# A change to a kernel

A Trainium2 kernel in Tile for eight cores. Each change is traced through the code before it is run; then its result is given, and at the end why.

## The inputs

From the reference program:

~~~python
kernel_name = 'mk_audio_tower_d1_tok_aud1d768_r4_af593a'
~~~

The reference program's inputs, by name, type and shape, before any split over the cores:

~~~text
x: bfloat16 [4, 120000]
L0_tok_cw0: bfloat16 [128, 1, 10]
L0_tok_cb0: bfloat16 [128]
L0_tok_gw0: bfloat16 [128]
L0_tok_gb0: bfloat16 [128]
L0_tok_cw1: bfloat16 [128, 128, 3]
L0_tok_cb1: bfloat16 [128]
L0_tok_gw1: bfloat16 [128]
L0_tok_gb1: bfloat16 [128]
L0_tok_cw2: bfloat16 [128, 128, 3]
L0_tok_cb2: bfloat16 [128]
L0_tok_gw2: bfloat16 [128]
L0_tok_gb2: bfloat16 [128]
L0_tok_cw3: bfloat16 [128, 128, 3]
L0_tok_cb3: bfloat16 [128]
L0_tok_gw3: bfloat16 [128]
L0_tok_gb3: bfloat16 [128]
L0_tok_cw4: bfloat16 [128, 128, 3]
L0_tok_cb4: bfloat16 [128]
L0_tok_gw4: bfloat16 [128]
L0_tok_gb4: bfloat16 [128]
L0_tok_cw5: bfloat16 [128, 128, 2]
L0_tok_cb5: bfloat16 [128]
L0_tok_gw5: bfloat16 [128]
L0_tok_gb5: bfloat16 [128]
L0_tok_pw: bfloat16 [192, 128]
L0_tok_pb: bfloat16 [192]
L0_attn_W_Q: bfloat16 [12, 192, 64]
L0_attn_b_Q: bfloat16 [12, 64]
L0_attn_W_K: bfloat16 [12, 192, 64]
L0_attn_b_K: bfloat16 [12, 64]
L0_attn_W_V: bfloat16 [12, 192, 64]
L0_attn_b_V: bfloat16 [12, 64]
L0_attn_W_O: bfloat16 [12, 64, 192]
L0_attn_b_O: bfloat16 [192]
L0_ffn_gate_w: bfloat16 [192, 8]
L0_ffn_gate_b: bfloat16 [8]
L0_ffn_w1: bfloat16 [8, 192, 768]
L0_ffn_b1: bfloat16 [8, 768]
L0_ffn_w2: bfloat16 [8, 768, 192]
L0_ffn_b2: bfloat16 [8, 192]
~~~

## The kernel

This version passes the check below. Parts that the changes do not touch are left out, as marked.

~~~python
import numpy as np
from concourse import mybir, bass
from concourse.libnrt import PhysicalAddress, get_dma_mask_from_physical
from concourse.replica_groups import logical_to_physical_core_id
F32 = mybir.dt.float32
BF = mybir.dt.bfloat16
F16 = mybir.dt.float16
I32 = mybir.dt.int32
ACT = mybir.ActivationFunctionType
ALU = mybir.AluOpType
AX = mybir.AxisListType.X
G8 = [list(range(8))]
T_L = [23999, 11999, 5999, 2999, 1499, 749]
C_L = [96, 48, 24, 12, 6, 3]
EPS = 1e-5
F_L = [1.0] + [125.0 * C_L[L] / T_L[L] for L in range(1, 5)] + [1.0]
P = 126
NB = 10
NF = 7
def input_shard_spec():
    return {
        "x": (("core_a", "core_b"), None),
        "L0_attn_W_Q": ("hbm", None, None),
        "L0_attn_b_Q": ("hbm", None),
        "L0_attn_W_K": ("hbm", None, None),
        "L0_attn_b_K": ("hbm", None),
        "L0_attn_W_V": ("hbm", None, None),
        "L0_attn_b_V": ("hbm", None),
        "L0_attn_W_O": ("hbm", None, None),
    }
def bf16(a):
    import ml_dtypes
    return np.ascontiguousarray(a).astype(ml_dtypes.bfloat16)
def f32(a):
    return np.ascontiguousarray(a).astype(np.float32)
class Pack:
    def __init__(self):
        self.parts, self.at, self.w = [], {}, 0
    def add(self, name, a):
        b = np.zeros((128, a.shape[1]))
        b[: a.shape[0]] = a
        self.at[name] = (self.w, a.shape[0], a.shape[1])
        self.parts.append(b)
        self.w += a.shape[1]
    def array(self):
        return np.concatenate(self.parts, 1)
def _ov(x, off, n, w):
    a = x[0:1, 0:w]
    return bass.AP(a.tensor, off, [[480, n], [1, w]])
def arms(tc, nc, send):
    for arm in tc.SwitchCoreId([mybir.EngineType.Pool]):
        lg = arm.logical
        r = lg % 8
        def route(t):
            ph = logical_to_physical_core_id((lg - r + t) % 128, arm.node_id_4, trn_type="TRN2")
            mask = get_dma_mask_from_physical(arm.pa.phys, ph)
            return PhysicalAddress.from_phys(ph), [e for e in range(16) if mask >> e & 1]
        def phys(t):
            return logical_to_physical_core_id((lg - r + t) % 128, arm.node_id_4, trn_type="TRN2")
        route.total = lambda: sum(bin(get_dma_mask_from_physical(phys(t), phys(0)) & 0xFFFF).count("1") for t in range(8))
        send(r, route)
def push(cc, sem, dst, src, route, t, engines=None):
    pa, eng = route(t)
    if engines is not None:
        eng = [e for e in eng if e in engines] if not isinstance(engines, int) else eng[:engines]
    cc.remote_dma(dst, src, remote_sem=sem, pid=pa.pnc, routing_id=pa.rid,
                  dma_engine_mask=sum(1 << e for e in eng))
def kernel(tc, ins, outs):
# ... lines 69 to 71 left out
    V, S, T, Q = nc.vector, nc.scalar, nc.tensor, nc.gpsimd
# ... lines 73 to 101 left out
    cf.add("nf", np.tile(-np.array(F_L[1:])[None], (128, 1)))
    cf.add("epf", np.tile(np.array([EPS / (2 * F_L[L]) for L in range(1, 5)] + [EPS])[None], (128, 1)))
    cft = nc.inline_tensor(f32(cf.array()), "cft")
    cg = Pack()
    cg.add("k128", np.tile(np.tile(128.0 * np.arange(3), 8)[None], (128, 1)))
# ... lines 107 to 109 left out
    cg.add("m24", np.tile(m24.reshape(1, 192), (128, 1)))
    cg.add("b7", np.tile(np.repeat(128.0 * np.arange(NB), 7)[None], (128, 1)))
    cg.add("ioc", np.arange(128)[:, None] + 128.0 * np.arange(NB)[None])
    cg.add("e8", np.tile(8.0 - np.arange(8)[None], (128, 1)))
    cgt = nc.inline_tensor(f32(cg.array()), "cgt")
    iott = nc.inline_tensor(np.tile(np.arange(NB * 128)[None], (125, 1)).astype(np.float16), "iott")
# ... lines 116 to 129 left out
    es = contextlib.ExitStack()
    with es:
        sb = es.enter_context(tc.sbuf_pool(name="sb", bufs=1))
        wk = es.enter_context(tc.sbuf_pool(name="wk", bufs=2))
        pm = es.enter_context(tc.psum_pool(name="pm", bufs=1))
        st_r = {L: sb.tile([128, 2], F32, name=f"str{L}") for L in (1, 2, 3, 4)}
        Y4 = sb.tile([128, 2, 6 * P], BF, name="Y4")
        prt_r = sb.tile([125, 3, 192], BF, name="prtr")
        fin = sb.tile([125, 8, 576], BF, name="fin")
        cwx = sb.tile([128, 13], BF, name="cwx")
        for k, n in enumerate(("cb", "gw", "gb")):
            nc.gpsimd.dma_start(out=cwx[:, 10 + k:11 + k], in_=ins[f"L0_tok_{n}0"][:].unsqueeze(1))
        cwp = sb.tile([128, 4, 128], BF, name="cwp")
        Q.memset(cwp[:], 0.0)
        XA = sb.tile([128, 512], BF, name="XA")
        XB = sb.tile([128, 512], BF, name="XB")
        uc = sb.tile([3, 10], BF, name="uc")
        wz = sb.tile([128, 512], BF, name="wz")
        ones16 = sb.tile([128, 128], BF, name="ones16")
# ... lines 149 to 153 left out
        epst = sb.tile([128, 1], F32, name="epst")
        Q.memset(epst[:], EPS)
        wrm = sb.tile([1, 2], F32, name="warm")
# ... lines 157 to 166 left out
        c16a = sb.tile([128, ca.w], BF, name="c16a")
        nc.scalar.dma_start(out=c16a[:], in_=cat[:, :])
        nc.sync.dma_start(out=cwx[:, 0:10], in_=ins["L0_tok_cw0"][:, 0, :])
        c32 = sb.tile([128, cf.w], F32, name="c32")
# ... lines 171 to 174 left out
        for L in range(1, 6):
            k = 3 if L < 5 else 2
            cwr[L] = cv.tile([128, 128 * k], BF, name=f"cwr{L}")
        nc.sync.dma_start(out=cwr[1][:], in_=ins["L0_tok_cw1"].rearrange("o i k -> o (i k)"))
        selc = sb.tile([128, 2, P], BF, name="selc")
        nc.sync.dma_start(out=selc[:].rearrange("p a b -> p (a b)"), in_=selt[bass.ds(s_sp * 128, 128), :])
        pcc = sb.tile([128, 8], F32, name="pcc")
        nc.sync.dma_start(out=pcc[:], in_=pct[bass.ds(s_sp * 128, 128), :])
        S.activation(wrm[:, 1:2], wrm[:, 0:1], ACT.Gelu_apprx_tanh)
        prm = cv.tile([24, 128], BF, name="prm")
# ... lines 185 to 188 left out
        def K16(n):
            o, r, w = cb_.at[n]
            return c16[0:r, o:o + w]
        def K32(n):
            if n in cf.at:
                o, r, w = cf.at[n]
                return c32[0:r, o:o + w]
            o, r, w = cg.at[n]
            return c32b[0:r, o:o + w]
# ... lines 198 to 201 left out
        pw = cv.tile([96, 2, 128], BF, name="pw")
        nc.sync.dma_start(out=pw[:], in_=ins["L0_tok_pw"].rearrange("(a p) c -> p a c", p=96))
        rows = sb.tile([1, 384], BF, name="rows")
        nc.sync.dma_start(out=rows[:, 0:192], in_=ins["L0_tok_pb"][None, :])
        nc.sync.dma_start(out=rows[:, 192:384], in_=ins["L0_attn_b_O"][None, :])
        c16 = sb.tile([128, cb_.w], BF, name="c16")
        nc.sync.dma_start(out=c16[:], in_=cbt[:, :])
        iot = sb.tile([125, NB * 128], F16, name="iot")
        nc.sync.dma_start(out=iot[:], in_=iott[:, :])
        onesh = sb.tile([125, 128], F16, name="onesh")
        Q.memset(onesh[:], 1.0)
        c32b = sb.tile([128, cg.w], F32, name="c32b")
        nc.sync.dma_start(out=c32b[:], in_=cgt[:, :])
        wq = {}
        for n in "QKV":
            a = sb.tile([128, 6, 64], BF, name=f"w{n}a")
            b = sb.tile([65, 6, 64], BF, name=f"w{n}b")
            W = ins[f"L0_attn_W_{n}"]
# ... lines 220 to 224 left out
        wo = sb.tile([128, 3, 192], BF, name="wo")
        nc.sync.dma_start(out=wo[:], in_=ins["L0_attn_W_O"].rearrange("h m d -> (h m) d").rearrange("(a p) d -> p a d", p=128))
        gwr = sb.tile([128, 2, 8], BF, name="gwr")
        nc.sync.dma_start(out=gwr[:, 0, :], in_=ins["L0_ffn_gate_w"][0:128, :])
        nc.sync.dma_start(out=gwr[0:64, 1, :], in_=ins["L0_ffn_gate_w"][128:192, :])
        gbt = sb.tile([125, 8], BF, name="gbt")
        g_ = ins["L0_ffn_gate_b"][None, :]
        nc.sync.dma_start(out=gbt[:], in_=bass.AP(g_.tensor, 0, [[0, 125], [1, 8]]))
        b2t = sb.tile([8, 192], BF, name="b2t")
# ... lines 234 to 237 left out
        cwf = cv.tile([128, 13], F32, name="cwf")
        prmT = sb.tile([128, 24], F32, name="prmT")
        ngw = cv.tile([128, 6], F32, name="ngw")
        cbg = cv.tile([128, 6], F32, name="cbg")
        cb2 = cv.tile([128, 6], F32, name="cb2")
        K1c = cv.tile([128, 6], F32, name="K1c")
        def par(L, k):
            return cwf[:, 10 + k:11 + k] if L == 0 else prmT[:, 3 * L + k:3 * L + k + 1]
        pg = pm.tile([120, 126], F32, name="m")
        def mm(o, l, r, st, sp=False):
            T.matmul(o, l, r, start=st, stop=sp, skip_group_check=True)
        def warm(o, n, w=512):
            for _ in range(n):
                mm(o[:, 0:w], ones16[:], wz[:, 0:w], True, True)
        sched = es.enter_context(contextlib.ExitStack())
        sched.enter_context(tc.manual_schedule(engines={mybir.EngineType.PE}))
        pdw = pd.tile([128, 512], F32, name="pdw")
        warm(pdw, 5)
        def gram(k):
            X_ = (XA, XB)[k]
            for i in range(4):
                mm(pg[:, 0:125], X_[0:125, 120 * i:120 * i + 120], X_[0:125, 120 * i:120 * i + 125], k == 0 and i == 0)
                mm(pg[:, 125:126], X_[0:125, 120 * i:120 * i + 120], ones16[0:125, 0:1], False, k == 1 and i == 3)
        XE = [cv.tile([125, 24, 32], BF, name=f"XE{k}") for k in range(2)]
        XT = cv.tile([128, 6, P], BF, name="XT")
        def expand(k, eng):
            a = (XA, XB)[k][0:125, 0:32]
            eng(out=XE[k][:], in_=bass.AP(a.tensor, a.offset, [a.ap[0], [20, 24], [1, 32]]))
        zz = cv.tile([120, 2, 125], F32, name="zz")
        R = cv.tile([120, 11], F32, name="R")
        ucf = cv.tile([3, 11], F32, name="ucf")
        ucn = cv.tile([3, 10], F32, name="ucn")
# ... lines 270 to 276 left out
        V.tensor_tensor(out=zz[:], in0=pg[:, 0:125].unsqueeze(1).to_broadcast([120, 2, 125]), in1=Mdo, op=ALU.mult)
        V.tensor_copy(out=R[:, 10:11], in_=pg[:, 125:126])
        V.tensor_reduce(out=R[:, 0:10].rearrange("p (a b) -> p a b", a=2), in_=zz[:].rearrange("p a (j b) -> p a b j", b=5), axis=AX, op=ALU.add)
        V.tensor_copy(out=ucf[:], in_=K32("msk"))
        V.tensor_tensor(out=ucf[:, 0:10], in0=uc[:], in1=K32("msk")[:, 0:10], op=ALU.mult)
        V.tensor_scalar_mul(out=ucn[:], in0=ucf[:, 0:10], scalar1=-1.0)
        V.tensor_copy(out=cwf[:], in_=cwx[:])
        t1 = pp.tile([11, 128], BF, name="tp")
        T.transpose(t1[:], cwx[:, 0:11], ident)
        wta = cv.tile([11, 128], F32, name="wta")
        S.copy(out=wta[:], in_=t1[:])
        wc0 = cv.tile([128, 4, 128], BF, name="wc0")
        t2 = pp.tile([128, 4, 128], BF, name="tp")
        for j in range(4):
            T.transpose(t2[:, j, :], cwp[:, j, :], ident)
        S.copy(out=wc0[:], in_=t2[:])
        def windows(h):
            px = pp.tile([128, 3, P], F32, name="tp")
            for qq in range(3):
                q = 3 * h + qq
                for k in range(2):
                    l = XE[k][:, 4 * q:4 * q + 4, :].rearrange("p g s -> p (g s)")
                    T.matmul(px[:, qq, :], l, selc[0:125, k, :], start=(k == 0), stop=(k == 1))
            return px
        px0 = windows(1)
        pt1 = pm.tile([11, 11], F32, name="m")
# ... lines 303 to 307 left out
        sg = cv.tile([11, 12], F32, name="sg")
        V.tensor_tensor(out=sg[:, 0:11], in0=pt1[:], in1=K32("csm"), op=ALU.mult)
        V.tensor_scalar_mul(out=sg[:, 11:12], in0=pt1[:, 10:11], scalar1=1.0 / T_L[0])
        px1 = windows(0)
        pv = pm.tile([128, 12], F32, name="m")
        T.matmul(pv[:], wta[:], sg[:], start=True, stop=True)
        ms0 = cv.tile([128, 2], F32, name="ms0")
        jk = cv.tile([128, 11], F32, name="jk")
        V.tensor_copy(out=ms0[:, 0:1], in_=pv[:, 11:12])
        V.tensor_tensor_reduce(out=jk[:], in0=pv[:, 0:11], in1=cwf[:, 0:11], scale=1.0, scalar=EPS, op0=ALU.mult, op1=ALU.add, accum_out=ms0[:, 1:2])
        S.copy(out=XT[:, 3:6, :], in_=px0[:])
        wc = {}
        def conv_weights(L, tile):
            k = 3 if L < 5 else 2
            wc[L] = cv.tile([128, k, 128], BF, name=f"wc{L}")
            t3 = tile()
            w3 = cwr[L][:].rearrange("o (i k) -> o k i", k=k)
            for j in range(k):
                T.transpose(t3[:, j, :], w3[:, j, :], ident)
            V.tensor_copy(out=wc[L][:], in_=t3[:, 0:k, :])
        conv_weights(1, lambda: pp.tile([128, 3, 128], BF, name="tp"))
        warm(pdw, 1)
        V.tensor_scalar_mul(out=ngw[:, 0:1], in0=cwf[:, 11:12], scalar1=-1.0)
        V.tensor_tensor(out=cbg[:, 0:1], in0=cwf[:, 10:11], in1=cwf[:, 11:12], op=ALU.mult)
        pst = pm.tile([128, 2], F32, name="m")
        mm(pst[:], K32("G"), ms0[:], True, True)
        def coef(L, pst):
            msq = cv.tile([128, 1], F32, name=f"ms{L}")
            v = cv.tile([128, 1], F32, name=f"v{L}")
            t = cv.tile([128, 1], F32, name=f"t{L}")
            rs = cv.tile([128, 1], F32, name=f"rs{L}")
            A = cv.tile([128, 1], F32, name=f"A{L}")
            B = cv.tile([128, 1], F32, name=f"B{L}")
# ... lines 341 to 348 left out
        W = sb.tile([128, 8, 1920], BF, name="W")
        w1b = sb.tile([65, 8, 768], BF, name="w1b")
        Q.tensor_copy(out=W[0:1, 0, 0:1], in_=A0[0:1, :])
        Q.tensor_copy(out=w1b[0:1, 0, 0:1], in_=A0[0:1, :])
# ... lines 353 to 355 left out
        V.tensor_copy(out=XT[:, 0:3, :], in_=px1[:])
        pwT = sb.tile([128, 192], BF, name="pwT")
        def params():
            t0 = pm.tile([128, 24], BF, name="m")
            T.transpose(t0[:], prm[:], ident[0:24, 0:24])
            V.tensor_copy(out=prmT[:], in_=t0[:])
            cbs, gws = prmT[:, 3:18:3], prmT[:, 4:19:3]
            Q.tensor_tensor(out=ngw[:, 1:6], in0=gws, in1=K32("nf"), op=ALU.mult)
            Q.tensor_tensor(out=cbg[:, 1:6], in0=gws, in1=cbs, op=ALU.mult)
            Q.tensor_tensor(out=cb2[:, 1:6], in0=cbs, in1=cbs, op=ALU.add)
            Q.tensor_tensor(out=K1c[:, 1:6], in0=cbs, in1=cbs, op=ALU.mult)
            Q.tensor_tensor(out=K1c[:, 1:6], in0=K1c[:, 1:6], in1=K32("epf"), op=ALU.add)
        pwc = sb.tile([128, 192], BF, name="pwc")
        pbT = sb.tile([128, 2], F32, name="pbT")
        one32 = sb.tile([1, 1], F32, name="one32")
        Q.memset(one32[:], 1.0)
        def proj_weights():
            t4 = pm.tile([128, 192], BF, name="m")
            for a in range(2):
                T.transpose(t4[:, 96 * a:96 * a + 96], pw[:, a, :], ident[0:96, 0:96])
            V.tensor_copy(out=pwT[:], in_=t4[:])
            pmn = cv.tile([128, 1], F32, name="pmn")
            V.tensor_reduce(out=pmn[:], in_=pwT[:], axis=AX, op=ALU.add)
            V.tensor_scalar_mul(out=pmn[:], in0=pmn[:], scalar1=1.0 / 192)
            Q.tensor_scalar(out=pwc[:], in0=pwT[:], scalar1=pmn[:], scalar2=None, op0=ALU.subtract)
        pbh = cv.tile([128, 2], BF, name="pbh")
        def proj_bias():
            t5 = pm.tile([128, 2], F32, name="m")
            mm(t5[:, 0:1], rows[:, 0:128], ones16[0:1, 0:1], True)
            mm(t5[0:64, 1:2], rows[:, 128:192], ones16[0:1, 0:1], False, True)
            V.tensor_copy(out=pbh[:, 0:1], in_=t5[:, 0:1])
            V.tensor_copy(out=pbh[0:64, 1:2], in_=t5[0:64, 1:2])
        def center_bias():
            t6 = pm.tile([128, 1], F32, name="m")
            mm(t6[:], ones16[:], pbh[:, 0:1], True)
            mm(t6[:], ones16[0:64, :], pbh[0:64, 1:2], False, True)
            bmn = cv.tile([128, 1], F32, name="bmn")
            V.tensor_scalar_mul(out=bmn[:], in0=t6[:], scalar1=1.0 / 192)
            V.tensor_scalar(out=pbT[:, 0:1], in0=pbh[:, 0:1], scalar1=bmn[:], scalar2=None, op0=ALU.subtract)
            V.tensor_scalar(out=pbT[0:64, 1:2], in0=pbh[0:64, 1:2], scalar1=bmn[0:64], scalar2=None, op0=ALU.subtract)
        gwc = sb.tile([128, 2, 2, 8], BF, name="gwc")
        def gate_weights():
            g0 = pm.tile([128, 8], F32, name="m")
            mm(g0[:], ones16[:], gwr[:, 0, :], True)
            mm(g0[:], ones16[0:64, :], gwr[0:64, 1, :], False, True)
            gm = cv.tile([128, 8], F32, name="gm")
            gc = cv.tile([128, 2, 8], F32, name="gc")
            V.tensor_scalar_mul(out=gm[:], in0=g0[:], scalar1=-1.0 / 192)
            for a, n in ((0, 128), (1, 64)):
                Q.tensor_tensor(out=gc[0:n, a, :], in0=gwr[0:n, a, :], in1=gm[0:n, :], op=ALU.add)
                Q.tensor_copy(out=gwc[0:n, 0, a, :], in_=gc[0:n, a, :])
                Q.tensor_tensor(out=gc[0:n, a, :], in0=gc[0:n, a, :], in1=gwc[0:n, 0, a, :], op=ALU.subtract)
                Q.tensor_copy(out=gwc[0:n, 1, a, :], in_=gc[0:n, a, :])
        side = {3: params}
        for L in range(2, 4):
            side[3 + L] = lambda L=L: conv_weights(L, lambda: pm.tile([128, 3, 128], BF, name="m"))
        ppre.close()
        h0 = cv.tile([128, 96, 128], BF, name="h0")
        hs = {0: h0}
        for L in (1, 2, 3):
            hs[L] = cv.tile([128, C_L[L], 128], BF, name=f"h{L}")
            Q.memset(hs[L][:, 1, 126:128], 0.0)
        Q.memset(h0[:, 0, 126:128], 0.0)
        y1 = cv.tile([128, 36, P], BF, name="y1")
        def taps(L, i):
            C = C_L[L - 1]
            if L == 1:
                return [(94, 0), (95, 0), (0, 1)] if i == 0 else [(2 * i - 2 + k, 0) for k in range(3)]
            return [(C - 1, 0), (0, 0), (1, 1)] if i == 0 else [(2 * i - 1 + k, 0) for k in range(3)]
        def conv_bank(L, py, i0, n):
            src = hs[L - 1]
            if i0 == 0:
                for k, (r, s) in enumerate(taps(L, 0)):
                    mm(py[:, 0:P], wc[L][:, k, :], src[:, r, s:s + P], k == 0, k == 2)
                a = 1
            else:
                a = 0
            if n > a:
                for k in range(3):
                    r = taps(L, i0 + a)[k][0]
                    mm(py[:, a * P:n * P], wc[L][:, k, :], src[:, r:r + 2 * (n - a) - 1:2, 0:P], k == 0, k == 2)
        bst = {L: cv.tile([128, 16, 6], F32, name=f"bst{L}") for L in range(1, 6)}
        er, K0, K1 = {}, {}, {}
        def bank_stats(L, py, i0, n, slot):
            p3 = py[:, 0:n * P].rearrange("c (r p) -> c r p", p=P)
            if i0 == 0:
                er[L] = cv.tile([128, 1], F32, name=f"er{L}")
                V.tensor_copy(out=er[L][:], in_=py[:, 124:125])
            V.bn_stats(out=bst[L][:, slot, :], in_=p3[:, :, 0:125])
        def kprep(L):
            e = cv.tile([128, 1], F32, name=f"e{L}")
            K0[L] = cv.tile([128, 1], F32, name=f"K0{L}")
            K1[L] = cv.tile([128, 1], F32, name=f"K1{L}")
            m = pcc[:, L:L + 1]
            Q.tensor_tensor(out=e[:], in0=er[L][:], in1=par(L, 0), op=ALU.add)
            Q.tensor_scalar(out=K0[L][:], in0=e[:], scalar1=m, scalar2=par(L, 0), op0=ALU.mult, op1=ALU.add)
            Q.tensor_tensor(out=e[:], in0=e[:], in1=e[:], op=ALU.mult)
            Q.tensor_scalar(out=K1[L][:], in0=e[:], scalar1=m, scalar2=K1c[:, L:L + 1], op0=ALU.mult, op1=ALU.add)
        def moments(L, nslot, k0, k1):
            mv = cv.tile([128, 2], F32, name=f"mv{L}")
            w = cv.tile([128, 1], F32, name=f"w{L}")
            so = cv.tile([128, 2], F32, name=f"so{L}")
            V.bn_aggr(out=mv[:], in_=bst[L][:, 0:nslot, :].rearrange("c a b -> c (a b)"))
            V.tensor_scalar(out=w[:], in0=mv[:, 0:1], scalar1=cb2[:, L:L + 1], scalar2=mv[:, 0:1], op0=ALU.add, op1=ALU.mult)
            V.tensor_scalar(out=so[:, 0:1], in0=mv[:, 0:1], scalar1=k0, scalar2=None, op0=ALU.add)
            V.scalar_tensor_tensor(out=so[:, 1:2], in0=mv[:, 1:2], scalar=k1, in1=w[:], op0=ALU.add, op1=ALU.add)
            return so
        def pair_stats(L, nslot, wt):
# ... lines 464 to 472 left out
            pst = pm.tile([128, 2], F32, name="m")
# ... lines 474 to 483 left out
        def gelu(out, in_, A, B):
            S.activation(out, in_, ACT.Gelu_apprx_tanh, bias=B[:], scale=A[:])
        def gelu_rows(h, a, n, py, A, B):
            if n > 4:
                gelu(h[:, a:a + n, 0:P].rearrange("c (a r) p -> c a r p", r=4),
                     py[:, 0:n // 4, 0:504].rearrange("c a (r p) -> c a r p", p=P), A, B)
            else:
                gelu(h[:, a:a + n, 0:P], py[:, 0:n * P].rearrange("c (r p) -> c r p", p=P), A, B)
        def l1_bank(m):
            pys[m] = py = py1.tile([128, 512], F32, name="py")
            conv_bank(1, py, 4 * m, 4)
            bank_stats(1, py, 4 * m, 4, m)
            if m == 8:
                kprep(1)
            if m < 9:
                V.tensor_copy(out=y1[:, 4 * m:4 * m + 4, :], in_=py[:, 0:504].rearrange("c (r p) -> c r p", p=P))
        for gi, grp in enumerate(groups):
            pc_ = pc0.tile([128, 2, 512], F32, name="pc")
# ... lines 502 to 514 left out
            elif gi == 1:
                warm(py1.tile([128, 512], F32, name="py"), 6)
        l1_bank(11)
        A1, B1 = pair_stats(1, 12, (pc_[:, 0, :], 6, 2, 5))
        Q.tensor_copy(out=W[0:1, 0, 768:769], in_=A1[0:1, :])
# ... lines 520 to 523 left out
        for L in (4, 5):
            conv_weights(L, lambda: pm.tile([128, 3, 128], BF, name="m"))
# ... lines 526 to 534 left out
        def two():
            return p2.tile([128, 2, 512], F32, name="two")
        def one():
            return p1.tile([128, 512], F32, name="one")
        def bank(L, b, py, n=4):
            conv_bank(L, py, n * b, n)
            bank_stats(L, py, n * b, n, b)
            if b == 0:
                kprep(L)
        def pair(L, b, t):
            conv_bank(L, t[:, 1, :], 4 * b + 4, 4)
            conv_bank(L, t[:, 0, :], 4 * b, 4)
            bank_stats(L, t[:, 1, :], 4 * b + 4, 4, b + 1)
            bank_stats(L, t[:, 0, :], 4 * b, 4, b)
# ... lines 549 to 554 left out
        A, B = pair_stats(2, 6, (u2, 6, 2, 8))
# ... lines 556 to 564 left out
        A, B = pair_stats(3, 3, (v1, 6, 2, 8))
# ... lines 566 to 571 left out
        for b, v_ in ((1, v1), (0, v0)):
            S.copy(out=Y4f[:, bass.ds(s_act * 756 + 378 * b, 378)], in_=v_[:, 0:378])
        arms(tc, nc, lambda r, route: push(cc, cc.sems[3], Y4[:, r & 1, :], Y4[:, r & 1, :], route, r ^ 1))
        p5 = two()
        A, B = pair_stats(4, 2, (p5[:, 0, :], 6, 2, 8))
        h4 = cv.tile([128, 2, 6 * P], BF, name="h4")
# ... lines 578 to 586 left out
        V.bn_stats(out=bst[5][:, 0, :], in_=p5r[:, 0, :, 0:125])
        V.bn_stats(out=bst[5][:, 1, :], in_=p5r[:, 1, 1:3, 0:125])
        V.bn_stats(out=bst[5][:, 2, :], in_=p5r[:, 1, 0, 0:124])
        so = moments(5, 3, par(5, 0), K1c[:, 5:6])
        pst = pm.tile([128, 2], F32, name="m")
        warm(u6, 6)
        mm(pst[:], K32("G"), so[:], True, True)
        warm(u6, 8)
        A5, B5 = coef(5, pst)
        c5 = sb.tile([128, 750], BF, name="c5")
        c5r = c5[:].rearrange("c (s p r) -> c s r p", s=2, r=3)
        sact = es.enter_context(contextlib.ExitStack())
        sact.enter_context(tc.manual_schedule(engines={mybir.EngineType.Activation}))
        gelu(c5r[:, :, 0:2, :], p5r[:, :, 1:3, 0:125], A5, B5)
        gelu(c5r[:, :, 2, :], p5r[:, :, 0, 0:125], A5, B5)
        pB.close()
        cvs.close()
        at = es.enter_context(tc.sbuf_pool(name="at", bufs=1, reuse_waits="tile"))
        pC = es.enter_context(contextlib.ExitStack())
        phc = pC.enter_context(tc.psum_pool(name="phc", bufs=2))
        xTa = at.tile([128, 768], BF, name="xTa")
        xTb = at.tile([65, 768], BF, name="xTb")
# ... lines 609 to 611 left out
        qT = at.tile([128, 3, 768], BF, name="qT")
        kT = at.tile([128, 3, 768], BF, name="kT")
        va = at.tile([128, 6, 6, 65], BF, name="va")
# ... lines 615 to 618 left out
        sq = at.tile([128, 2, 2, 375], BF, name="sq")
        lnv = at.tile([128, 2, 375], F32, name="lnv")
        xh = at.tile([128, 2, 375], F32, name="xh")
        hc = {}
        for s in range(2):
            c = c5[:, 375 * s:375 * s + 375]
            for a, n in ((0, 128), (1, 64)):
                hc[s, a] = h = phc.tile([128, 512], F32, name=f"hc{a}")
                mm(h[0:n, 0:375], pwc[:, 128 * a:128 * a + n], c, True, True)
                if s == 0:
                    V.tensor_scalar(out=xh[0:n, a, :], in0=h[0:n, 0:375], scalar1=pbT[0:n, a:a + 1], scalar2=None, op0=ALU.add)
                    V.tensor_tensor(out=sq[0:n, s, a, :], in0=xh[0:n, a, :], in1=xh[0:n, a, :], op=ALU.mult)
                else:
                    S.activation(sq[0:n, s, a, :], h[0:n, 0:375], ACT.Square, bias=pbT[0:n, a:a + 1])
        uw = pm.tile([128, 512], F32, name="m")
        warm(uw, 3)
        for s in range(2):
            ss = phc.tile([128, 512], F32, name="ss")
# ... lines 637 to 640 left out
            for a, n, x_ in ((0, 128, xTa), (1, 64, xTb)):
                V.scalar_tensor_tensor(out=x_[0:n, 375 * s:375 * s + 375], in0=hc[s, a][0:n, 0:375], scalar=pbT[0:n, a:a + 1], in1=lnv[0:n, s, :], op0=ALU.add, op1=ALU.mult)
        warm(uw, 9)
        pC.close()
        pZ = es.enter_context(contextlib.ExitStack())
        pz = pZ.enter_context(tc.psum_pool(name="pz", bufs=1))
        pD = es.enter_context(contextlib.ExitStack())
        pqk = pD.enter_context(tc.psum_pool(name="pqk", bufs=3))
        turn = [0]
        def bank1(shape, dt=F32):
            turn[0] ^= 1
            return pz.tile(shape, dt, name="z") if turn[0] else pm.tile(shape, dt, name="m")
        c5o = at.tile([128, 375], BF, name="c5o")
        hres = at.tile([125, 3, 192], F32, name="hres")
        def proj(n, t, s, eng=None, wide=False):
            dst = qT if n == "Q" else kT
            ps = pqk.tile([128, 2, 512], F32, name="ps")[:, 0, :] if wide else bank1([128, 512])
            wa, wb = wq[n]
            c = slice(375 * s, 375 * s + 375)
            mm(ps[:, 0:375], wa[:, 2 * t:2 * t + 2, :].rearrange("d h m -> d (h m)"), xTa[:, c], True)
            mm(ps[:, 0:375], wb[:, 2 * t:2 * t + 2, :].rearrange("d h m -> d (h m)"), xTb[:, c], False, True)
            (eng or V.tensor_copy)(out=dst[:, t, c], in_=ps[:, 0:375])
        def val(t):
            ps = bank1([128, 512])
            a, b = wq["V"]
            c = slice(128 * t, 128 * t + 128)
            mm(ps[:, 0:384], xTa[:, c], a[:].rearrange("d h m -> d (h m)"), True)
            mm(ps[:, 0:384], xTb[:, c], b[:].rearrange("d h m -> d (h m)"), False, True)
            V.tensor_copy(out=va[:, t, :, 0:64], in_=ps[:, 0:384].rearrange("p (h m) -> p h m", m=64))
# ... lines 670 to 676 left out
        z = at.tile([128, 6, 6, 64], BF, name="z")
        rca = at.tile([128, 6, 6], F32, name="rca")
        ptp = pD.enter_context(tc.sbuf_pool(name="ptp", bufs=4))
        prob = {}
        def scores(t, pi):
            pss = []
            for hh in range(2):
                if pi == 0:
                    prob[2 * t + hh] = ptp.tile([128, 2688], BF, name="pts")
                pss.append(pqk.tile([128, 2, 512], F32, name="ps")[:].rearrange("p a b -> p (a b)"))
# ... lines 687 to 702 left out
        def weigh(h, parts=(0, 1, 2)):
# ... lines 704 to 712 left out
            if 2 in parts:
                V.reciprocal(out=rca[:, h, :], in_=zp[:, :, 64])
                V.tensor_tensor(out=z[:, :, h, :], in0=zp[:, :, 0:64], in1=rca[:, h, :].unsqueeze(2).to_broadcast([128, 6, 64]), op=ALU.mult)
        zT = at.tile([128, 3, 768], BF, name="zT")
        def flip(a):
            pt = bank1([128, 768], BF)
            for qt in range(6):
                T.transpose(pt[:, 128 * qt:128 * qt + 128], z[:, qt, 2 * a:2 * a + 2, :].rearrange("p h m -> p (h m)"), ident)
            V.tensor_copy(out=zT[:, a, :], in_=pt[:])
        def residual():
            V.tensor_copy(out=c5o[:], in_=c5[:, bass.ds(s_dve * 375, 375)])
            for r0, n in ((0, 2), (2, 1)):
                ps = bank1([128, 512])
                for k in range(n):
                    o = ps[0:125, 192 * k:192 * k + 192]
                    mm(o, c5o[:, r0 + k:r0 + k + 373:3], pwT[:], k == 0)
                    mm(o, ones16[0:1, 0:125], rows[:, 0:192], False, True)
                V.tensor_copy(out=hres[:, r0:r0 + n, :], in_=ps[0:125, 0:192 * n].rearrange("p (a d) -> p a d", d=192))
        hlf = at.tile([1, 125], BF, name="hlf")
        Q.memset(hlf[:], 0.5)
        part = at.tile([125, 2, 3, 192], BF, name="part")
        phs = {}
        def w_out(s, a):
            if a == 0:
                phs[s] = pqk.tile([128, 2, 512], F32, name="ps")
            for r in range(3):
                o = phs[s][0:125, r // 2, 192 * (r % 2):192 * (r % 2) + 192]
                if a == 0:
                    mm(o, hlf[:], rows[:, 192:384], r != 1)
                mm(o, zT[:, a, 375 * s + r:375 * s + r + 373:3], wo[:, a, :], False, a == 2)
        def w_evac():
            for s in range(2):
                (S.copy if s else V.tensor_copy)(out=part[:, s, 0:2, :], in_=phs[s][0:125, 0, 0:384].rearrange("p (a d) -> p a d", d=192))
                (S.copy if s else V.tensor_copy)(out=part[:, s, 2, :], in_=phs[s][0:125, 1, 0:192])
        proj("K", 0, 0, wide=True)
        proj("Q", 0, 0, S.copy, wide=True)
        proj("K", 0, 1)
        proj("Q", 0, 1, S.copy)
        scores(0, 0)
        proj("K", 1, 0)
# ... lines 753 to 785 left out
        okf = at.tile([128, 36], F32, name="okf")
        oks = at.tile([128, 1], BF, name="oks")
        bad = at.tile([1, 1], I32, name="bad")
        rcf = rca[:].rearrange("p h q -> p (h q)")
        flip(2)
        V.tensor_scalar(out=okf[:], in0=rcf, scalar1=1e-30, scalar2=None, op0=ALU.is_ge)
        V.scalar_tensor_tensor(out=okf[:], in0=rcf, scalar=1e24, in1=okf[:], op0=ALU.is_le, op1=ALU.mult)
        V.tensor_reduce(out=oks[:], in_=okf[:], axis=AX, op=ALU.min)
# ... lines 794 to 796 left out
        V.tensor_scalar(out=bad[:], in0=pbd[0:1, 0:1], scalar1=127.5, scalar2=None, op0=ALU.is_lt)
# ... lines 798 to 801 left out
        sched.close()
        unsafe = nc.values_load(bad[0:1, 0:1], min_val=0, max_val=1)
        with tc.If(unsafe > 0):
            sc = at.tile([128, 768], F32, name="sc")
            pb16 = at.tile([128, 768], BF, name="pb16")
            pTt = at.tile([128, 768], BF, name="pTt")
            trm = at.tile([128, 768], F32, name="trm")
            msk = at.tile([128, 1408], BF, name="msk")
            sm = at.tile([128, 4], F32, name="sm")
            nc.sync.dma_start(out=msk[:], in_=caut[:, :])
            zf = z[:].rearrange("p q h m -> p (q h m)")
            vf = va[:].rearrange("p k h m -> p (k h m)")
            qc = at.tile([64, 2, 768], BF, name="qc")
            kc = at.tile([64, 2, 768], BF, name="kc")
            with tc.For_i(0, 3, 1) as t:
                for hh in range(2):
                    for dst, src in ((qc, qT), (kc, kT)):
                        V.tensor_copy(out=dst[:, hh, :], in_=src[64 * hh:64 * hh + 64].rearrange("c t n -> c (t n)")[:, bass.ds(t * 768, 768)])
                with tc.For_i(0, 6, 1) as qt:
                    V.tensor_copy(out=trm[:], in_=msk[:, bass.ds(640 - 128 * qt, 768)])
                    for hh in range(2):
                        o = 64 * hh
                        ps = pqk.tile([128, 2, 512], F32, name="ps")[:].rearrange("p a b -> p (a b)")
                        for a, b in ((0, 512), (512, 768)):
                            mm(ps[:, a:b], qc[:].rearrange("c t n -> c (t n)")[:, bass.ds(qt * 128 + 768 * hh, 128)], kc[:, hh, a:b], True, True)
                        V.scalar_tensor_tensor(out=sc[:], in0=ps[:, 0:768], scalar=0.125, in1=trm[:], op0=ALU.mult, op1=ALU.mult)
                        V.scalar_tensor_tensor(out=sc[:], in0=trm[:], scalar=1e5, in1=sc[:], op0=ALU.mult, op1=ALU.add)
# ... lines 829 to 833 left out
                        pt = pz.tile([128, 768], BF, name="z")
# ... lines 835 to 837 left out
                        zp = pm.tile([128, 65], F32, name="m")
                        for i in range(6):
                            mm(zp[:], pTt[:, 128 * i:128 * i + 128], vf[:, bass.ds(t * 130 + (i * 390 + hh * 65), 65)], i == 0, i == 5)
                        V.reciprocal(out=sm[:, 2:3], in_=zp[:, 64:65])
                        V.tensor_scalar(out=zf[:, bass.ds(t * 128 + qt * 384 + o, 64)], in0=zp[:, 0:64], scalar1=sm[:, 2:3], scalar2=None, op0=ALU.mult)
            with tc.For_i(0, 3, 1) as t:
                pt = pm.tile([128, 768], BF, name="m")
                for qt in range(6):
                    T.transpose(pt[:, 128 * qt:128 * qt + 128], zf[:, bass.ds(t * 128 + qt * 384, 128)], ident)
                V.tensor_copy(out=zT[:].rearrange("c t n -> c (t n)")[:, bass.ds(t * 768, 768)], in_=pt[:])
            for s in range(2):
                for a in range(3):
# ... lines 850 to 852 left out
        x2 = at.tile([125, 3, 192], F32, name="x2")
        x2h = at.tile([125, 3, 192], BF, name="x2h")
        pre = at.tile([125, 3, 192], F32, name="pre")
        V.tensor_tensor(out=pre[:].rearrange("p a d -> p (a d)"), in0=hres[:].rearrange("p a d -> p (a d)"),
                        in1=part[:].rearrange("p s a d -> p (s a d)")[:, bass.ds(s_dve * 576, 576)], op=ALU.add)
        cc.wait_inc(cc.sems[4], 16, acquire=[prt_r[:]])
        pD.close()
        pZ.close()
        pF = es.enter_context(contextlib.ExitStack())
        pr = pF.enter_context(tc.psum_pool(name="pr", bufs=1))
        b6 = at.tile([125, 3, 6], F32, name="ln2b")
        mv = at.tile([125, 3, 2], F32, name="ln2mv")
        ve = at.tile([125, 3], F32, name="ln2ve")
        rs = at.tile([125, 3], F32, name="ln2rs")
        nm = at.tile([125, 3], F32, name="ln2nm")
        pta = pr.tile([128, 3, 128], BF, name="pta2")
        ptb = pr.tile([64, 3, 128], BF, name="ptb2")
        for r in range(3):
            V.tensor_tensor(out=x2[:, r, :], in0=pre[:, r, :], in1=prt_r[:, r, :], op=ALU.add)
            S.copy(out=x2h[:, r, :], in_=x2[:, r, :])
            V.bn_stats(out=b6[:, r, :], in_=x2[:, r, :])
            T.transpose(pta[:, r, 0:125], x2h[:, r, 0:128], ident[0:125, 0:125])
# ... lines 875 to 877 left out
        V.tensor_scalar(out=ve[:], in0=mv[:, :, 1], scalar1=EPS, scalar2=None, op0=ALU.add)
        Q.tensor_tensor(out=rs[:], in0=ve[:], in1=K32("nh")[0:125, 0:3], op=ALU.pow)
        xga = at.tile([128, 3, 125], BF, name="xga")
        xgb = at.tile([64, 3, 125], BF, name="xgb")
        S.copy(out=xga[:], in_=pta[:, :, 0:125])
        V.tensor_copy(out=xgb[:], in_=ptb[:, :, 0:125])
        pl = pr.tile([125, 3, 8], F32, name="pl")
# ... lines 885 to 888 left out
        lg = at.tile([125, 3, 8], F32, name="lg")
        for r in range(3):
            V.scalar_tensor_tensor(out=lg[:, r, :], in0=pl[:, r, :], scalar=rs[:, r:r + 1], in1=gbt[:], op0=ALU.mult, op1=ALU.add)
        mx = at.tile([125, 3], F32, name="mx")
        oh = at.tile([125, 3, 8], F32, name="oh")
        V.tensor_reduce(out=mx[:], in_=lg[:], axis=AX, op=ALU.max)
        V.tensor_tensor(out=oh[:], in0=lg[:], in1=mx[:].unsqueeze(2).to_broadcast([125, 3, 8]), op=ALU.is_equal)
        e8 = K32("e8")[0:125, :].unsqueeze(1).to_broadcast([125, 3, 8])
        V.tensor_tensor(out=oh[:], in0=oh[:], in1=e8, op=ALU.mult)
        V.tensor_reduce(out=mx[:], in_=oh[:], axis=AX, op=ALU.max)
        oh16 = at.tile([125, 3, 8], BF, name="oh16")
        V.tensor_tensor(out=oh16[:], in0=mx[:].unsqueeze(2).to_broadcast([125, 3, 8]), in1=e8, op=ALU.is_equal)
        xm = at.tile([125, 3, 193], BF, name="xm")
        Q.memset(xm[:, :, 192:193], 1.0)
        Q.tensor_tensor(out=nm[:], in0=mv[:, :, 0], in1=rs[:], op=ALU.mult)
        Q.tensor_scalar_mul(out=nm[:], in0=nm[:], scalar1=-1.0)
        for r in range(3):
            S.activation(xm[:, r, 0:192], x2[:, r, :], ACT.Identity, bias=nm[:, r:r + 1], scale=rs[:, r:r + 1])
        prk = pr.tile([128, 4, 8], F32, name="prk")
# ... lines 908 to 913 left out
        z24 = at.tile([128, 8, 3], F32, name="z24")
        V.tensor_tensor(out=z24[:], in0=prk[:, 3, :].unsqueeze(2).to_broadcast([128, 8, 3]), in1=K32("k128").rearrange("p (e k) -> p e k", k=3), op=ALU.is_gt)
        m24_ = at.tile([128, 8, 24], F32, name="m24_")
        V.tensor_tensor(out=m24_[:], in0=z24[:].rearrange("p e k -> p (e k)").unsqueeze(1).to_broadcast([128, 8, 24]), in1=K32("m24").rearrange("p (e k) -> p e k", k=24), op=ALU.mult)
        off = at.tile([128, 8], F32, name="off")
        V.tensor_reduce(out=off[:], in_=m24_[:], axis=AX, op=ALU.add)
        sl3 = at.tile([125, 3, 8], F32, name="sl3")
        V.tensor_tensor(out=sl3[:], in0=prk[0:125, 0:3, :], in1=off[0:125, :].unsqueeze(1).to_broadcast([125, 3, 8]), op=ALU.add)
        V.tensor_tensor(out=sl3[:], in0=sl3[:], in1=oh16[:], op=ALU.mult)
        slot = at.tile([125, 3], F32, name="slot")
        V.tensor_reduce(out=slot[:], in_=sl3[:], axis=AX, op=ALU.add)
        ebf = at.tile([1, NB, 7], F32, name="ebf")
        V.tensor_tensor(out=ebf[:], in0=off[0:1, 1:8].unsqueeze(1).to_broadcast([1, NB, 7]), in1=K32("b7")[0:1, :].rearrange("p (b k) -> p b k", k=7), op=ALU.is_le)
        eb = at.tile([1, NB], F32, name="eb")
        V.tensor_reduce(out=eb[:], in_=ebf[:], axis=AX, op=ALU.add)
        ebi = at.tile([1, NB], I32, name="ebi")
        V.tensor_copy(out=ebi[:], in_=eb[:])
        nbf = at.tile([1, 1], F32, name="nbf")
        nbi = at.tile([1, 1], I32, name="nbi")
        V.tensor_reduce(out=nbf[:], in_=z24[0:1].rearrange("p e k -> p (e k)"), axis=AX, op=ALU.add)
        V.tensor_copy(out=nbi[:], in_=nbf[:])
        Pm = at.tile([125, 3, NB * 128], BF, name="Pm")
        dg = at.tile([125, 3, 125], F16, name="dg")
        sbc = at.tile([128, 375], F16, name="sbc")
        for r in range(3):
            V.tensor_scalar(out=Pm[:, r, 0:NF * 128], in0=iot[:, 0:NF * 128], scalar1=slot[:, r:r + 1], scalar2=None, op0=ALU.is_equal)
        for r in range(3):
            V.tensor_scalar(out=dg[:, r, :], in0=ident[0:125, 0:125], scalar1=slot[:, r:r + 1], scalar2=None, op0=ALU.mult)
        poh = pr.tile([8, 3, 128], BF, name="poh")
        for r in range(3):
            T.transpose(poh[:, r, 0:125], oh16[:, r, :], ident[0:125, 0:125])
        ohT = at.tile([8, 3, 125], BF, name="ohT")
        S.copy(out=ohT[:], in_=poh[:, :, 0:125])
        pF.close()
        pG = es.enter_context(contextlib.ExitStack())
        phT = pG.enter_context(tc.psum_pool(name="phT", bufs=4))
        pyo = pG.enter_context(tc.psum_pool(name="pyo", bufs=1))
        pfo = pG.enter_context(tc.psum_pool(name="pfo", bufs=1))
        wbp = pG.enter_context(tc.sbuf_pool(name="wbp", bufs=3))
        ys = at.tile([128, NB, 192], BF, name="ys")
        xsa = at.tile([128, NB * 128], BF, name="xsa")
        xsb = at.tile([65, NB * 128], BF, name="xsb")
        PT = at.tile([128, NB, 375], BF, name="PT")
        pf = pfo.tile([125, 2, 512], F32, name="pf")
        sG = pG.enter_context(tc.manual_schedule(engines={mybir.EngineType.PE}))
        def out_of(r):
            return pf[:, r // 2, 192 * (r % 2):192 * (r % 2) + 192]
        def gather(b0, n):
            c = slice(128 * b0, 128 * (b0 + n))
            for dst, f0, f1, eng in ((xsa, 0, 128, V.tensor_copy), (xsb, 128, 193, S.copy)):
                px = phT.tile([128, 512], F32, name="phT")
                for k in range(n):
                    for r in range(3):
                        mm(px[0:f1 - f0, 128 * k:128 * k + 128], xm[:, r, f0:f1], Pm[:, r, 128 * (b0 + k):128 * (b0 + k) + 128], k == 0 and r == 0, r == 2)
                eng(out=dst[:, c], in_=px[0:f1 - f0, 0:128 * n])
        hT = {}
        S.activation(wk.tile([1, 2], F32, name="wg")[:], part[0:1, 0, 0, 0:2], ACT.Gelu)
        def up(b):
            ev = nc.vector.value_load(ebi[0:1, b:b + 1], min_val=0, max_val=7)
            wb = wbp.tile([128, 1920], BF, name="wb")
            wbb = wbp.tile([65, 768], BF, name="wbb")
            V.tensor_copy(out=wb[:], in_=W[:].rearrange("p e f -> p (e f)")[:, bass.ds(ev * 1920, 1920)])
            V.tensor_copy(out=wbb[:], in_=w1b[:].rearrange("p e f -> p (e f)")[:, bass.ds(ev * 768, 768)])
            c = slice(128 * b, 128 * b + 128)
            h = wbp.tile([128, 6, 128], BF, name="hT")
            for u in range(2):
                ph = phT.tile([128, 512], F32, name="phT")
                for k in range(3):
                    f = 3 * u + k
                    o = ph[:, 128 * k:128 * k + 128]
                    mm(o, wb[:, f:768:6], xsa[:, c], k == 0)
                    mm(o, wbb[:, f:768:6], xsb[:, c], False, True)
                S.activation(h[:, 3 * u:3 * u + 3, :].rearrange("p a b -> p (a b)"), ph[:, 0:384], ACT.Gelu)
            hT[b] = h, wb
        def down(b):
            h, wb = hT[b]
            py = pyo.tile([128, 192], F32, name="pyo")
            for f in range(6):
                mm(py[:], h[:, f, :], wb[:, 768 + 192 * f:960 + 192 * f], f == 0, f == 5)
            S.copy(out=ys[:, b, :], in_=py[:])
        def combine(b):
            for r in range(3):
                mm(out_of(r), PT[:, b, 125 * r:125 * r + 125], ys[:, b, :], False, b == NF - 1)
        def token_rows(b0, b1):
            pbc = phT.tile([128, 512], F32, name="phT")
            mm(pbc[:, 0:375], onesh[:], dg[:].rearrange("p a b -> p (a b)"), True, True)
            S.copy(out=sbc[:], in_=pbc[:, 0:375])
            for b in range(b0, b1):
                V.tensor_scalar(out=PT[:, b, :], in0=sbc[:], scalar1=K32("ioc")[:, b:b + 1], scalar2=None, op0=ALU.is_equal)
        def run(b0, b1, more):
            for b in range(b0, b1):
                up(b)
                if b >= b0 + 1:
                    down(b - 1)
                if b >= b0 + 2:
                    combine(b - 2)
                if b in more:
                    gather(*more[b])
            down(b1 - 1)
            combine(b1 - 2)
            combine(b1 - 1)
        for r in range(3):
            mm(out_of(r), ohT[:, r, :], b2t[:], r != 1)
        nblk = nc.values_load(nbi[0:1, 0:1], min_val=0, max_val=NB)
        with tc.If(nblk > NF):
            for r in range(3):
                V.tensor_scalar(out=Pm[:, r, NF * 128:NB * 128], in0=iot[:, NF * 128:NB * 128], scalar1=slot[:, r:r + 1], scalar2=None, op0=ALU.is_equal)
            gather(NF, NB - NF)
            token_rows(NF, NB)
            run(NF, NB, {})
        gather(0, 4)
        token_rows(0, NF)
        run(0, NF, {1: (4, NF - 4)})
        fo = at.tile([125, 3, 192], BF, name="fo")
        for r in range(3):
            V.tensor_tensor(out=fo[:, r, :], in0=out_of(r), in1=x2[:, r, :], op=ALU.add)
        pG.close()
        def send_out(r, route):
            push(cc, cc.sems[5], fin[:, r, :], fo[:].rearrange("p a d -> p (a d)"), route, 0)
            if r == 0:
                cc.wait_inc(cc.sems[5], route.total(), acquire=[fin[:]])
        arms(tc, nc, send_out)
        for r in range(8):
            b, s = r // 2, r % 2
            n = 125 - s
            eng = nc.sync if r % 2 == 0 else nc.scalar
            eng.dma_start(out=out[b, 375 * s:375 * s + 3 * n, :].rearrange("(p t) d -> p (t d)", t=3), in_=fin[0:n, r, :])
        for b in range(4):
            nc.sync.dma_start(out=out[b, 747:749, :].rearrange("t d -> (t d)").unsqueeze(0), in_=fin[124:125, 2 * b + 1, 0:384])
~~~

## The check

Each version is built for the chip and then run in the instruction-level simulator with its race detector on. The run must end, and the outputs must be finite and agree with the reference within bounds. A version can fail by a data race, a semaphore race, a deadlock, NaN or inf, wrong values, a read of memory that it has not written, or a refusal by the build. The simulator fills memory that was never written with NaN and refuses most reads of bytes that still belong to an earlier tile. Tile gives a tile its slot at its first write; tiles of one tag take their slots in the order in which the code first writes them, while other ready work may be reordered; a deadlock over slots is found when the kernel is built. The race detector takes semaphore waits and drains, with what follows from them, as order. Queue order serves between TensorE's matmuls and transposes, except in the row-tile case below; on another engine it does not order a compute instruction's write after an earlier compute instruction's read, whatever the distance. It also counts as data races, when nothing orders them, two engines on one PSUM bank and 32-partition quadrant, reads included; two matmuls from different row tiles of one tiling mode into one bank and quadrant; and two Pool instructions in which different Q7 cores both read or both write the same 16 partitions, the cores being counted from each operand's start partition. A wait on an engine's compute instruction covers its earlier compute instructions. Most reads of SBUF or PSUM bytes last written under another tensor's name are refused, padding included.

## Change 1, to the kernel above

~~~diff
--- before.py
+++ after.py
@@ -860,6 +860,10 @@
         pZ.close()
         pF = es.enter_context(contextlib.ExitStack())
         pr = pF.enter_context(tc.psum_pool(name="pr", bufs=1))
+        sG = es.enter_context(contextlib.ExitStack())
+        sG.enter_context(tc.manual_schedule(engines={mybir.EngineType.PE}))
+        uw = pm.tile([128, 512], F32, name="m")
+        warm(uw, 6)
         b6 = at.tile([125, 3, 6], F32, name="ln2b")
         mv = at.tile([125, 3, 2], F32, name="ln2mv")
         ve = at.tile([125, 3], F32, name="ln2ve")
@@ -881,11 +885,13 @@
         xgb = at.tile([64, 3, 125], BF, name="xgb")
         S.copy(out=xga[:], in_=pta[:, :, 0:125])
         V.tensor_copy(out=xgb[:], in_=ptb[:, :, 0:125])
+        warm(uw, 2)
         pl = pr.tile([125, 3, 8], F32, name="pl")
         for r in range(3):
             for k in range(2):
                 mm(pl[:, r, :], xga[:, r, :], gwc[:, k, 0, :], k == 0)
                 mm(pl[:, r, :], xgb[:, r, :], gwc[0:64, k, 1, :], False, k == 1)
+        warm(uw, 6)
         lg = at.tile([125, 3, 8], F32, name="lg")
         for r in range(3):
             V.scalar_tensor_tensor(out=lg[:, r, :], in0=pl[:, r, :], scalar=rs[:, r:r + 1], in1=gbt[:], op0=ALU.mult, op1=ALU.add)
@@ -935,8 +941,9 @@
         Pm = at.tile([125, 3, NB * 128], BF, name="Pm")
         dg = at.tile([125, 3, 125], F16, name="dg")
         sbc = at.tile([128, 375], F16, name="sbc")
-        for r in range(3):
-            V.tensor_scalar(out=Pm[:, r, 0:NF * 128], in0=iot[:, 0:NF * 128], scalar1=slot[:, r:r + 1], scalar2=None, op0=ALU.is_equal)
+        for c0, c1 in ((0, 128), (128, NF * 128)):
+            for r in range(3):
+                V.tensor_scalar(out=Pm[:, r, c0:c1], in0=iot[:, c0:c1], scalar1=slot[:, r:r + 1], scalar2=None, op0=ALU.is_equal)
         for r in range(3):
             V.tensor_scalar(out=dg[:, r, :], in0=ident[0:125, 0:125], scalar1=slot[:, r:r + 1], scalar2=None, op0=ALU.mult)
         poh = pr.tile([8, 3, 128], BF, name="poh")
@@ -944,6 +951,7 @@
             T.transpose(poh[:, r, 0:125], oh16[:, r, :], ident[0:125, 0:125])
         ohT = at.tile([8, 3, 125], BF, name="ohT")
         S.copy(out=ohT[:], in_=poh[:, :, 0:125])
+        warm(uw, 4)
         pF.close()
         pG = es.enter_context(contextlib.ExitStack())
         phT = pG.enter_context(tc.psum_pool(name="phT", bufs=4))
@@ -955,7 +963,6 @@
         xsb = at.tile([65, NB * 128], BF, name="xsb")
         PT = at.tile([128, NB, 375], BF, name="PT")
         pf = pfo.tile([125, 2, 512], F32, name="pf")
-        sG = pG.enter_context(tc.manual_schedule(engines={mybir.EngineType.PE}))
         def out_of(r):
             return pf[:, r // 2, 192 * (r % 2):192 * (r % 2) + 192]
         def gather(b0, n):
@@ -968,12 +975,26 @@
                 eng(out=dst[:, c], in_=px[0:f1 - f0, 0:128 * n])
         hT = {}
         S.activation(wk.tile([1, 2], F32, name="wg")[:], part[0:1, 0, 0, 0:2], ACT.Gelu)
+        def weights(b):
+            pool, n = (at, "0") if b == 0 else (wbp, "")
+            wb = pool.tile([128, 1920], BF, name="wb" + n)
+            wbb = pool.tile([65, 768], BF, name="wbb" + n)
+            Wf = W[:].rearrange("p e f -> p (e f)")
+            bf = w1b[:].rearrange("p e f -> p (e f)")
+            if b == 0:
+                eq = nc.gpsimd.value_load(ebi[0:1, b:b + 1], min_val=0, max_val=7)
+                ea = nc.scalar.value_load(ebi[0:1, b:b + 1], min_val=0, max_val=7)
+                Q.tensor_copy(out=wb[:, 0:768], in_=Wf[:, bass.ds(eq * 1920, 768)])
+                S.copy(out=wbb[:], in_=bf[:, bass.ds(ea * 768, 768)])
+                Q.tensor_copy(out=wb[:, 768:1920], in_=Wf[:, bass.ds(eq * 1920 + 768, 1152)])
+            else:
+                ev = nc.vector.value_load(ebi[0:1, b:b + 1], min_val=0, max_val=7)
+                V.tensor_copy(out=wb[:], in_=Wf[:, bass.ds(ev * 1920, 1920)])
+                V.tensor_copy(out=wbb[:], in_=bf[:, bass.ds(ev * 768, 768)])
+            return wb, wbb
+        first = weights(0)
         def up(b):
-            ev = nc.vector.value_load(ebi[0:1, b:b + 1], min_val=0, max_val=7)
-            wb = wbp.tile([128, 1920], BF, name="wb")
-            wbb = wbp.tile([65, 768], BF, name="wbb")
-            V.tensor_copy(out=wb[:], in_=W[:].rearrange("p e f -> p (e f)")[:, bass.ds(ev * 1920, 1920)])
-            V.tensor_copy(out=wbb[:], in_=w1b[:].rearrange("p e f -> p (e f)")[:, bass.ds(ev * 768, 768)])
+            wb, wbb = weights(b) if b else first
             c = slice(128 * b, 128 * b + 128)
             h = wbp.tile([128, 6, 128], BF, name="hT")
             for u in range(2):
@@ -1003,12 +1024,12 @@
         def run(b0, b1, more):
             for b in range(b0, b1):
                 up(b)
+                if b in more:
+                    gather(*more[b])
                 if b >= b0 + 1:
                     down(b - 1)
                 if b >= b0 + 2:
                     combine(b - 2)
-                if b in more:
-                    gather(*more[b])
             down(b1 - 1)
             combine(b1 - 2)
             combine(b1 - 1)
@@ -1021,9 +1042,9 @@
             gather(NF, NB - NF)
             token_rows(NF, NB)
             run(NF, NB, {})
-        gather(0, 4)
+        gather(0, 1)
         token_rows(0, NF)
-        run(0, NF, {1: (4, NF - 4)})
+        run(0, NF, {0: (1, 3), 2: (4, NF - 4)})
         fo = at.tile([125, 3, 192], BF, name="fo")
         for r in range(3):
             V.tensor_tensor(out=fo[:, r, :], in0=out_of(r), in1=x2[:, r, :], op=ALU.add)
@@ -1038,5 +1059,4 @@
             n = 125 - s
             eng = nc.sync if r % 2 == 0 else nc.scalar
             eng.dma_start(out=out[b, 375 * s:375 * s + 3 * n, :].rearrange("(p t) d -> p (t d)", t=3), in_=fin[0:n, r, :])
-        for b in range(4):
-            nc.sync.dma_start(out=out[b, 747:749, :].rearrange("t d -> (t d)").unsqueeze(0), in_=fin[124:125, 2 * b + 1, 0:384])
+        nc.scalar.dma_start(out=out[:, 747:749, :].rearrange("b t d -> b (t d)").unsqueeze(0), in_=fin[124:125, 1::2, 0:384])
~~~

### Trace

1. The hunks, in order.
 - After `pZ.close()`: PE manual schedule `sG` now enters on `es`, and `uw` (pool `pm`, tag "m", one bank) gets 6 warm matmuls.
 - Around the gate: `warm(uw, 2)` before `pl`, `warm(uw, 6)` after.
 - `Pm`: columns 0:896 are built as 0:128 and 128:896 per r.
 - After `ohT`: `warm(uw, 4)`. The old `sG` line goes.
 - `weights(b)`: block 0 gets `wb0` and `wbb0` in pool `at`, filled by Pool and ScalarE. Other blocks keep VectorE and pool `wbp`.
 - `run`: `gather` moves ahead of `down`.
 - Calls: `gather(0, 1)`, and `more` = {0: (1, 3), 2: (4, 3)}.
 - Output tail: four sync DMAs become one scalar DMA.

2. PSUM space. In the pF phase `pm` holds 1 bank and `pr` shows `pta2`, `ptb2`, `pl`, `prk`, `poh`, one bank each, so 6 of 8. In pG: `phT` 4, `pyo` 1, `pfo` 2 (the tile is 125x2x512 fp32, 4 KiB), `pm` 1, so 8 of 8. `uw` adds no bank because tag "m" already exists.

3. Does `uw` wait for ever on its slot? The nearest earlier users of tag "m" are `bank1` tiles and those inside the If. They are evacuated by lines such as `V.tensor_copy(out=zT[:, a, :], in_=pt[:])`, all before `uw` in the code. No printed "m" tile follows until the last `warm(uw, 4)`. Lines 875 to 877 and 908 to 913 are left out and not guessed at. The slot is obtainable.

4. Are the warm operands legal and written? `mm(o[:, 0:w], ones16[:], wz[:, 0:w], True, True)` is K=128, M=128, N=512 bf16 into one 2 KiB bank. `ones16` and `wz` are the operands used since the first `warm(pdw, 5)`. The Trainium skill says `first_mm` clears written bits only in the output's bank. `uw` is live beside `pta`, `pl` and `poh` in separate banks, so their groups keep their bits. No other engine accesses `uw`, so no two-engine bank conflict arises among its own accesses.

5. PE order from `uw` onward is now program order. The sequence is warm 6, transposes into `pta`/`ptb`, warm 2, `pl`, warm 6, `prk`, `poh`, warm 4, then the `pf` bias. Each needs values made earlier in the text: `xga` precedes `pl`, and `oh16` precedes `poh`. In `pl`, r=1 with k=0 clears the bank's bits after r=0 has finished its four matmuls, so no partial sum is lost. No cycle appears.

6. Manual-schedule lifetime. `sG` now outlives `pG.close()` and covers `arms(tc, nc, send_out)`. An `arms` call for `cc.sems[3]` already ran while `sched` held PE manual, and `tc.If(nblk > NF)` already sat inside `sG`. The old `sched.close()` precedes the new entry, so PE scopes do not nest. At exit `es` unwinds in reverse of entry.

7. `Pm` split. For r = 0, 1, 2: 0:128, then 128:896, with `iot` sliced alike. The union is 0:896, as before. `gather(0, 1)` reads 0:128, `gather(1, 3)` 128:512, `gather(4, 3)` 512:896. The If branch writes and reads 896:1280. Every read column has a writer.

8. `weights(0)` offsets. `eq` lies in 0..7. The first copy takes 768 columns from 1920*eq, the second 1152 from 1920*eq+768; at eq = 7 the end is 13440+1920 = 15360 = 8*1920. `wbb` ends at 7*768+768 = 6144 = 8*768. All 1920 and 768 destination columns are written.

9. Engine legality. Pool copies bf16 SBUF to SBUF with no PSUM operand; ScalarE does the same on 65 partitions. ScalarE register offsets already occur in `Y4f[:, bass.ds(s_act * 756 + 378 * b, 378)]`. `ebi` is written by `V.tensor_copy(out=ebi[:], in_=eb[:])` before both loads, and Tile tracks that read. The two Pool copies start every operand at partition 0, so core k serves the same 16 partitions in both, and their output columns are disjoint. No Q7 race follows.

10. Does another block overwrite `wb0`? `run(NF, NB, {})` uses b = 7, 8, 9, which are nonzero, so it takes `wbp` tiles. `first` is read only by `up(0)` and `down(0)` in the last run. Tile orders PE's reads after both Pool pieces and the ScalarE copy.

11. SBUF space. `at` grows by 3840+1536 = 5376 bytes. Rough printed sums: `sb` about 78,500 (`W` 30,720, `w1b` 12,288, `fin` 9,216), `at` about 101,000 with the addition, then the larger of `ptp` (4*5376 = 21,504) and `wbp` (3*6912 = 20,736). That is about 201,000 of about 212,800 usable. Some tiles and constant widths are left out, so the total is an estimate, with about 12 KB of room.

12. The run loop. b=0: `up(0)` reads `xsa` 0:128 from `gather(0, 1)`, then `gather(1, 3)` fills 128:512. b=1: `up(1)` reads 128:256, then `down(0)`. b=2: `up(2)`, `gather(4, 3)` fills 512:896, `down(1)`, `combine(0)`. b=4 reads 512:640, present. b=6 reads 768:896, then `down(5)`, `combine(4)`; the tail does `down(6)`, `combine(5)`, `combine(6)`. All seven blocks combine once.

13. Slots in the loop. `phT` has 4: gather 2, `pbc` 1, `up(0)` 2, gather 2, and each earlier tile has its evacuation issued before its slot is wanted again. `wb` tags: blocks 1, 2, 3 hold three slots, and block 4 needs block 1, freed by `down(1)` in trip 2. `hT`: block 3 needs block 0, freed by `down(0)` in trip 1. `pyo` has one slot, freed by `S.copy(out=ys...)`, whose matmuls precede it. Moving `gather` first leaves PE and ScalarE agreeing on order even if ScalarE is still manual.

14. Accumulation in `pf`. Bias matmuls start with r=0 (bank 0), r=1 without start in disjoint columns of bank 0, and r=2 with start in bank 1. `combine` never starts. PE order keeps these first, and the warm matmuls touch another bank.

15. Output DMA. `out[:, 747:749, :]` becomes [1, 4, 384]; `fin[124:125, 1::2, 0:384]` picks 1, 3, 5, 7, also [1, 4, 384]. Element b is `fin[124, 2b+1]`, the old source. Odd main DMAs end at row 375+372 = 747, so no overlap. The partition is dim 0 and the later step of 1152 elements stays within the 4608-element row. `fin` is acquired by `cc.wait_inc(cc.sems[5], ...)` as before, and Tile orders the scalar DMA after it. No semaphore count changes.

16. Weighing. No fault is met on the printed lines. The riskiest new access is PE reading `wb0`, filled by Pool from a register offset; the exact bounds of step 8 and Tile's tracked dependency close it. Residual doubt lies in the partly unseen space total and the longer manual schedule. The forecast is a pass.

Verdict before the run: it passes the check (chance of passing: 84 in 100).

### Result

The version passed the check.

## Why change 1 passed

A near version deadlocked:

~~~text
concourse.bass_interp.DeadlockException: Deadlock detected!
Tile wb_4956 (needed by I-4924, BassTileConditionalBlock from kernel.py::1038) is waiting for a slot of tag 'wb' (without tag= or offset=, a tile's tag is its name) of pool 'wbp' (bufs=3); only 1 of that tag's slots is held (by wb_4884), but this control-flow block can't start until as many are free as its body uses.
If the tiles on a line above must be live at the same time, raise bufs= for their tag or give some of them another tag.
Core 0, ins I-5080, InstMatmult from kernel.py::248 deadlocked waiting for instruction I-5047, InstMatmult from kernel.py::248 to start in instruction I-5080
[cut]
~~~

From that version to this one:

~~~diff
--- before.py
+++ after.py
@@ -977,6 +977,7 @@
         S.activation(wk.tile([1, 2], F32, name="wg")[:], part[0:1, 0, 0, 0:2], ACT.Gelu)
         def weights(b):
-            wb = wbp.tile([128, 1920], BF, name="wb")
-            wbb = wbp.tile([65, 768], BF, name="wbb")
+            pool, n = (at, "0") if b == 0 else (wbp, "")
+            wb = pool.tile([128, 1920], BF, name="wb" + n)
+            wbb = pool.tile([65, 768], BF, name="wbb" + n)
             Wf = W[:].rearrange("p e f -> p (e f)")
             bf = w1b[:].rearrange("p e f -> p (e f)")
~~~

The easiest place to break is the slot count of tag `wb` across `with tc.If(nblk > NF)`. `first = weights(0)` is written before that block, but `up(0)` and `down(0)` read it only in `run(0, NF, ...)` after it. Inside the block `run(NF, NB, {})` brings in blocks 7, 8 and 9, three `wb` tiles, and `wbp` has `bufs=3`.

The rule comes from the message, here for tag `wb`, of which the body's own tiles hold no slot yet: this control-flow block cannot start until as many slots are free as its body uses. In the near version block 0 also came from `wbp`. Its message says one slot is held by wb_4884, which is block 0's tile, the only `wb` tile written before the block, so only two were free for a body that uses three. The release lay behind the block, in matmuls that follow it in the manually scheduled PE order.

The line `pool, n = (at, "0") if b == 0 else (wbp, "")` gives block 0 its own tags `wb0` and `wbb0` in pool `at`. All three slots of `wb`, and of `wbb`, are then free at the block. `hT` has no early holder, since `up(0)` allocates it after the block. In the kernel before the change no `wbp` tile was written before the block, which protected it there.

On a chip. No chip run of this version is shown, and a pass in the simulator leaves that open.

The trace in hindsight. The outcome was right, but the trace never tested the deciding risk. Step 10 had the parts: blocks 7, 8 and 9 take `wbp` tiles, and `first` is read only in the last run. It asked only about overwriting, not about slots held across the If. Step 13 counted `wb` slots for the final run alone, and step 16 ranked a tracked read of `wb0` as the riskiest access instead.

The recounts hold: 5376 added bytes, 15360 and 6144 as end offsets, row 747. Step 11 rests partly on left-out widths; the result settles that the space suffices. It also settles step 16's doubt about the longer manual schedule, and step 3's about left-out lines, for this build.

To carry over. When a tile's first write is hoisted above a Tile `If`, its last read stays below in a manually scheduled order, and the body's own tiles of that tag hold no slot yet, count the slots of its tag that the block's body uses and check that this many are free beside the held one.
